# A change to a kernel

A Trainium2 kernel in Tile for eight cores. Each change is traced through the code before it is run; then its result is given, and at the end why.

## The inputs

From the reference program:

~~~python
kernel_name = 'mk_conv_preact_d4_conv_nchw32_r4_824ed0'
~~~

The reference program's inputs, by name, type and shape, before any split over the cores:

~~~text
x: bfloat16 [16, 32, 64, 64]
L0_conv_weights_r: bfloat16 [4, 32, 32, 8, 16]
L0_conv_weights_i: bfloat16 [4, 32, 32, 8, 16]
L1_conv_gain: bfloat16 [1, 6]
L2_conv_weight: bfloat16 [32, 32, 5, 5]
L3_conv_weights: bfloat16 [32, 32, 64, 64]
~~~

## The kernel

This version passes the check below. Parts that the changes do not touch are left out, as marked.

~~~python
import numpy as np
import ml_dtypes
from concourse import mybir
from concourse.libnrt import PhysicalAddress, get_dma_mask_from_physical, logical_to_physical_core_id
BF = mybir.dt.bfloat16
FP = mybir.dt.float32
ALU = mybir.AluOpType
ACT = mybir.ActivationFunctionType
AX = mybir.AxisListType
GROUPS = [list(range(8))]
ALL = ("core_a", "core_b", "hbm")
def input_shard_spec():
    return {
        "x": (ALL, None, None, None),
        "L0_conv_weights_r": (None, None, None, None, ALL),
        "L0_conv_weights_i": (None, None, None, None, ALL),
        "L3_conv_weights": (ALL, None, None, None),
    }
def make_consts():
    C, F = {}, {}
    n = np.arange(64)
    th = 2*np.pi*np.outer(n, n)/64
    cos, sin = np.cos(th), np.sin(th)
    e2 = np.eye(2)
    kxs = list(range(14)) + list(range(50, 64))
    def fwd(halves, extra, order, dc):
        blk = {"r": cos, "-r": -cos, "i": -sin, "-i": sin}
        cols = []
        for a in range(2):
            for k in zip(*halves):
                for kk in k:
                    cols += [blk[order[a][0]][kk], blk[order[a][1]][kk]]
        if extra is not None:
            for a in range(2):
                cols += [blk[order[a][0]][extra], blk[order[a][1]][extra]]
        m = np.array(cols).T
        w = m.shape[1] + (2 if dc else 0)
        out = np.zeros((2, 64, 2, w))
        for p in range(2):
            out[p, :, p, :m.shape[1]] = m
            if dc:
                out[p, :, p, -1] = 0.5
                out[1-p, :, p, -1] = -0.5
        return out.reshape(128, 2*w)
# ... lines 45 to 60 left out
    def fin(cr, ci):
        K = cr.shape[0]
        out = np.zeros((2, 2, 2, 2, K, 2, 64))
        for gb in range(2):
            for p in range(2):
                out[0, gb, gb, p, :, p] = cr
                out[1, gb, gb, p, :, p] = ci
        return np.concatenate(list(out.reshape(4, 4*K, 128)), 1)
# ... lines 69 to 90 left out
    C["sob"] = np.tile(np.concatenate([sm, df], 1)/32, (2, 1))
# ... lines 92 to 119 left out
    P, NB = 8, 6
# ... lines 121 to 130 left out
    F["mw"] = np.repeat(np.tile(np.transpose(wk, (2, 0, 1)), (8, 1, 1)), 2, 0).reshape(128, 48)
    F["hf"] = np.repeat(np.tile(0.5*hk.T, (8, 1)), 2, 0)
# ... lines 133 to 135 left out
    F["bm"] = np.tile(np.eye(2), (64, 1))
    F["avf"] = np.full((128, 128), 1/8192)
    C["b2n"] = -np.sqrt(8)*C["b2"]
    F["sob1"] = np.tile(-C["sob"].sum(0, keepdims=True), (128, 1))
    return C, F
FIRST = ("f0", "avg", "c0", "s0", "c0z", "on0", "fk", "ones")
SECOND = ("k1", "k2", "ident", "e0r", "e0i", "g0")
def kernel(tc, ins, outs):
    nc = tc.nc
    x, out = ins["x"], outs[0]
    C, F = make_consts()
    V, S, T, G = nc.vector, nc.scalar, nc.tensor, nc.gpsimd
    with tc.sbuf_pool(name="sb", bufs=1) as sb, \
# ... lines 149 to 151 left out
        mm, tp = T.matmul, T.transpose
        pid = nc.partition_id()
        def ps():
            return pp.tile([128, 512], FP, name="ps", tag="ps")
        def psb():
            return pp.tile([128, 1024], BF, name="ps", tag="ps")
        def psk():
            return pk.tile([128, 512], FP, name="pk", tag="pk")
        turn = [0]
        def evac(o, i):
            turn[0] += 1
            if turn[0] % 2:
                V.tensor_copy(o, i)
            else:
                S.copy(o, i)
        x0 = sb.tile([128, 16, 2, 64], BF, name="x0")
# ... lines 168 to 171 left out
        K = {}
        def load_consts(names, tag, eng):
# ... lines 174 to 180 left out
            t = sb.tile([128, arr.shape[1]], BF, name="cs_" + tag)
# ... lines 182 to 189 left out
        ft = sb.tile([128, fp.shape[1]], FP, name="cs_f")
        nc.sync.dma_start(out=ft[:], in_=fd[:, :])
        Q, MW, HF, GM, SG = ft[:, 0:128], ft[:, 128:176], ft[:, 176:184], ft[:, 184:200], ft[:, 200:201]
        SOB1 = ft[:, 332:460]
        BM, AVF, SG2 = ft[:, 201:203], ft[:, 203:331], ft[:, 331:332]
        W0 = sb.tile([128, 2, 2, 32, 16], BF, name="W0")
# ... lines 196 to 202 left out
        Wk = sb.tile([128, 32, 2, 64], BF, name="Wk")
# ... lines 204 to 209 left out
        V2 = sb.tile([128, 32, 8, 5], BF, name="V2")
        G.memset(V2[:], 0.0)
        gn = sb.tile([128, 6], BF, name="gn")
        nc.sync.dma_start(out=gn[:], in_=ins["L1_conv_gain"][0:1, :].to_broadcast([128, 6]))
        def late_loads():
            load_consts(tuple(n for n in C if n not in FIRST + SECOND), "c", nc.scalar)
            cw = ins["L2_conv_weight"].rearrange("o c u v -> c o (u v)")
            for hr in range(4):
                nc.scalar.dma_start(
                    out=V2[32 * hr:32 * hr + 32, :, hr:hr + 5, :].rearrange("c o u v -> c o (u v)"), in_=cw)
        wu = sb.tile([128, 512], BF, name="wu")
        V.memset(wu[:], 0.0)
        wq = sb.tile([128, 1], FP, name="wq")
        S.activation(wq[:], wu[:, 0:1], ACT.Sqrt)
        def busy(n):
            p = psk()
            for _ in range(n):
                mm(p[:], lhsT=wu[:, 0:128], rhs=wu[:], start=True, stop=True)
        W0c = sb.tile([128, 14, 2, 2, 32], BF, name="W0c")
        KB = sb.tile([128, 16, 8, 2, 2, 8, 4], BF, name="KB", tag="big")
        KN = sb.tile([128, 8, 2, 2, 8, 4], BF, name="KN")
# ... lines 231 to 234 left out
        def relay0():
            for bd, lo, n in ((0, 0, 6), (1, 6, 8)):
                o = W0c[:, lo:lo + n].rearrange("p k y v o -> p v o k y")
                i = W0[:, bd, :, :, 0:2 * n].rearrange("p v o (k y) -> p v o k y", y=2)
                V.tensor_scalar(o[:, 0], i[:, 0], SG, None, ALU.mult)
                V.tensor_copy(o[:, 1], i[:, 1])
        Ks = sb.tile([128, 8, 17, 8, 4], BF, name="Ks")
        G.memset(Ks[64:128, :, 16].rearrange("p s w o -> p s (w o)"), 0.0)
        X3 = sb.tile([128, 8, 2, 17, 8], BF, name="X3")
        G.memset(X3[64:128, :, :, 16], 0.0)
        kturn = [0]
        def kevac(o, i, eng):
            kturn[0] += 1
            if eng == "V" or (eng is None and kturn[0] % 2):
                V.tensor_copy(o, i)
            else:
                S.copy(o, i)
        YK = sb.tile([128, 2, 132, 32], BF, name="YK", tag="k17")
        def kgen():
# ... lines 254 to 259 left out
            for kp in range(17):
                p = psk()
                m = 128 if kp < 16 else 64
                for a in range(2):
                    for i, n in ((0, "k1"), (1, "k2")):
                        col = 64 * i + 4 * kp if kp < 16 else 128 + 2 * i
                        mm(p[0:m, a * 128:(a + 1) * 128], lhsT=YK[:, a, col:col + m // 32].rearrange("p k c -> p (k c)"),
                           rhs=K[n], start=i == 0, stop=i == 1)
# ... lines 268 to 272 left out
        kit = kgen()
        next(kit)
        def ksteps(n, eng=None):
            for _ in range(n):
                kit.send(eng)
        def a2a(dst, src):
            with tc.collective(replica_groups=GROUPS, shared_outs=[dst[:]], sems=1) as cc:
                (recv,) = cc.sems
                cc.remote_dma_broadcast_einops(dst[:], src[:], remote_sem=recv, rearrange="R p S f -> S p R f")
                cc.wait_inc(recv, 16, acquire=[dst[:]])
        def rstd(name, mean, e2, n, eps=1e-5):
            v = sb.tile([128, n], FP, name=name + "_v")
            V.tensor_tensor(v[:], mean, mean, ALU.mult)
            V.scalar_tensor_tensor(v[:], e2, eps, v[:], ALU.add, ALU.subtract)
            r = sb.tile([128, n], FP, name=name + "_r")
            S.activation(r[:], v[:], ACT.Sqrt)
            V.reciprocal(r[:], r[:])
            return r
        bw = lambda t: t.rearrange("p g (b w) -> p g b w", b=2)
        out_r = {}
        def rstd_c(name, ms):
            t = sb.tile([128, 4, 16], FP, name=name + "_t")
            V.tensor_tensor(t[:].rearrange("p (k b) g -> p k b g", k=2), ms[:].rearrange("p (k g b) -> p k b g", g=16, b=2),
                            GM.unsqueeze(1).unsqueeze(1).to_broadcast([128, 2, 2, 16]), ALU.mult)
            yield
            s = sb.tile([128, 4], FP, name=name + "_sel")
            V.tensor_reduce(s[:], t[:], AX.X, ALU.add)
            yield
            out_r[name] = rstd(name, s[:, 0:2], s[:, 2:4], 2)
        def stats_w(name, xt, sq):
            p = ps()
            for k, t in enumerate((xt, sq)):
                for hb in range(16):
                    mm(p[:, 2 * k:2 * k + 2], lhsT=t[:, 4 * hb:4 * hb + 4].rearrange("p h c -> p (h c)"),
                             rhs=K["on2"], start=hb == 0, stop=hb == 15)
            s = sb.tile([128, 4], FP, name=name + "_s")
            V.tensor_copy(s[:], p[:, 0:4])
            p2 = ps()
            mm(p2[:, 0:4], lhsT=Q, rhs=s[:], start=True, stop=True)
            ms = sb.tile([128, 4], FP, name=name + "_ms")
            V.tensor_copy(ms[:], p2[:, 0:4])
            return ms
        def stats1(p, xt, sq, gs):
            for k, t in enumerate((xt, sq)):
                for g in gs:
                    mm(p[:, 16 * k + g:16 * k + g + 1], lhsT=t[:, g], rhs=K["ones"], start=True, stop=True)
        x0f = x0[:].rearrange("p g b w -> p g (b w)")
        busy(10)
        sq0 = sb.tile([128, 16, 128], BF, name="sq0", tag="sq")
        Y0 = sb.tile([128, 114, 32], BF, name="Y0", tag="Y")
        pst = ps()
        def fwd(Y, xt, f, w, gs, eng):
            for g in gs:
                p = ps()
                mm(p[:, 0:2 * w], lhsT=xt[:, g], rhs=f, start=True, stop=True)
                o, i = Y[:, :, 2 * g:2 * g + 2].rearrange("p k c -> p c k"), p[:, 0:2 * w].rearrange("p (c k) -> p c k", c=2)
                if eng[g] == "V":
                    V.tensor_copy(o, i)
                else:
                    S.copy(o, i)
        def stat_mm(k, t):
            tv = bw(t)
            for a in range(8):
                mm(pst[:, k * 256:(k + 1) * 256].rearrange("p (g b w) -> p g b w", g=16, b=2), lhsT=K["avg"],
                   rhs=tv[:, :, :, 8 * a:8 * a + 8], start=a == 0, stop=a == 7)
        e0 = "SVSVSSVSVSVSVSVS"
        V.tensor_tensor(sq0[:, 0:8], x0f[:, 0:8], x0f[:, 0:8], ALU.mult)
        fwd(Y0, x0f, K["f0"], 114, range(0, 8), e0)
        V.tensor_tensor(sq0[:, 8:16], x0f[:, 8:16], x0f[:, 8:16], ALU.mult)
        stat_mm(0, x0f)
        stat_mm(1, sq0[:])
        fwd(Y0, x0f, K["f0"], 114, range(8, 14), e0)
        ms0 = sb.tile([128, 64], FP, name="ms0")
        V.tensor_reduce(ms0[:], pst[:].rearrange("p (k w) -> p k w", w=8), AX.X, ALU.add)
        c0 = rstd_c("n0", ms0)
        next(c0)
        fwd(Y0, x0f, K["f0"], 114, range(14, 16), e0)
        for _ in c0:
            pass
        r0 = out_r["n0"]
        X0 = sb.tile([128, 8, 2, 14, 2], BF, name="X0")
        p = ps()
        pv = p[:, 0:448].rearrange("p (k b y) -> p k b y", b=2, y=16)
        def lhs(Y, col, n):
            return Y[:, col:col + n].rearrange("p k c -> p (k c)")
        for kp in range(14):
            o = pv[:, kp]
            if kp == 0:
                mm(o[0:64], lhsT=lhs(Y0, 0, 2), rhs=K["c0z"], start=True, stop=False)
                mm(o[0:64], lhsT=lhs(Y0, 112, 2), rhs=K["on0"], start=False, stop=False)
                mm(o[0:64], lhsT=lhs(Y0, 56, 2), rhs=K["s0"], start=False, stop=True)
                mm(o[64:128], lhsT=lhs(Y0, 2, 2), rhs=K["c0"], start=True, stop=False)
                mm(o[64:128], lhsT=lhs(Y0, 58, 2), rhs=K["s0"], start=False, stop=True)
            else:
                mm(o, lhsT=lhs(Y0, 4 * kp, 4), rhs=K["c0"], start=True, stop=False)
                mm(o, lhsT=lhs(Y0, 56 + 4 * kp, 4), rhs=K["s0"], start=False, stop=True)
        for b in range(2):
            V.tensor_scalar(X0[:, :, b].rearrange("p s k y -> p k s y"),
                            pv[:, :, b].rearrange("p k (s y) -> p k s y", y=2), r0[:, b:b + 1], None, ALU.mult)
        X0r = sb.tile([128, 8, 56], BF, name="X0r")
        a2a(X0r, X0[:].rearrange("p s b k y -> p s (b k y)"))
        ksteps(2)
        relay0()
        ksteps(10)
        late_loads()
        busy(1)
        xr = X0r[:].rearrange("p r (b k y) -> p (r b) k y", k=14, y=2)
        p = ps()
        pv0 = p[:, 0:448].rearrange("p (k y r) -> p k y r", k=14, y=2)
        w0v = W0c[:].rearrange("p k y v o -> p k y (v o)")
        for kp in range(14):
            for y in range(2):
                for hf in range(2):
                    lo = 64 * hf
                    mm(pv0[lo:lo + 64, kp, y],
                             lhsT=w0v[lo:lo + 64, kp, y],
                             rhs=xr[lo:lo + 64, :, kp, y], start=True, stop=True)
        P0 = sb.tile([128, 8, 2, 2, 14], BF, name="P0")
        for y in range(2):
            evac(P0[:, :, y].rearrange("p s b k -> p k s b"), pv0[:, :, y].rearrange("p k (s b) -> p k s b", b=2))
        D0 = sb.tile([128, 8, 56], BF, name="D0")
        a2a(D0, P0[:].rearrange("p s y b k -> p s (y b k)"))
        ksteps(12)
        busy(2)
        d0v = D0[:].rearrange("p r (z k) -> p (r z) k", k=14)
        T0 = sb.tile([32, 2, 32, 2, 14], BF, name="T0")
        t0w = T0[:].rearrange("p r o a k -> p a (r o) k")
        for k0 in range(0, 14, 7):
            p = psb()
            for kp in range(k0, k0 + 7):
                tp(p[0:32, (kp - k0) * 128:(kp - k0 + 1) * 128], d0v[:, :, kp], K["ident"])
# ... lines 404 to 406 left out
        Vs = sb.tile([112, 8, 2, 128], BF, name="Vs")
        t0f = T0[:].rearrange("p r o a k -> p r (o a k)")
        for q0 in range(0, 8, 2):
            p = ps()
            for j in range(2):
                for r, e in ((0, "e0r"), (1, "e0i")):
# ... lines 413 to 415 left out
        x1 = sb.tile([128, 16, 128], BF, name="x1")
        x0q = x0[:].rearrange("p (q a) b w -> p a q w b", a=2)
        x1q = x1[:].rearrange("p (q a) (w b) -> p a q w b", a=2, b=2)
        pst = ps()
        sq1 = sb.tile([128, 16, 128], BF, name="sq1", tag="sq")
        for gb in range(2):
            for qh in range(2):
                p = ps()
                for r in range(2):
                    mm(p[:], lhsT=K["g0"][0:112, (2 * r + gb) * 128:(2 * r + gb + 1) * 128],
                             rhs=Vs[:, 4 * qh:4 * qh + 4, r], start=r == 0, stop=r == 1)
                V.tensor_tensor(x1q[:, gb, 4 * qh:4 * qh + 4], p[:].rearrange("p (q w b) -> p q w b", b=2, w=64),
                                x0q[:, gb, 4 * qh:4 * qh + 4], ALU.add)
                gs = slice(8 * qh + gb, 8 * qh + gb + 7, 2)
                S.activation(sq1[:, gs], x1[:, gs], ACT.Square)
                if (gb, qh) != (0, 0):
                    stats1(pst, x1, sq1, last)
                ksteps(2, "S")
                last = range(8 * qh + gb, 8 * qh + gb + 7, 2)
        busy(1)
        stats1(pst, x1, sq1, last)
        ksteps(4, "S")
        mt = sb.tile([128, 6, 8], FP, name="mt")
        V.tensor_tensor(mt[:], MW.rearrange("p (n k) -> p n k", k=8), gn[:].unsqueeze(2).to_broadcast([128, 6, 8]), ALU.mult)
        m0 = sb.tile([128, 8], FP, name="m0")
        V.tensor_reduce(m0[:], mt[:].rearrange("p n k -> p k n"), AX.X, ALU.add)
        V.tensor_scalar(m0[:], m0[:], 0.0, None, ALU.max)
        m1 = sb.tile([128, 8], FP, name="m1")
        V.tensor_tensor(m1[:], m0[:], HF, ALU.mult)
        sm1 = sb.tile([128, 2, 16, 2], FP, name="sm1")
        V.tensor_tensor(sm1[:], pst[:, 0:32].rearrange("p (k g) -> p k g", k=2).unsqueeze(3).to_broadcast([128, 2, 16, 2]),
                        BM.unsqueeze(1).unsqueeze(1).to_broadcast([128, 2, 16, 2]), ALU.mult)
        p = ps()
        mm(p[:, 0:64], lhsT=AVF, rhs=sm1[:].rearrange("p k g b -> p (k g b)"), start=True, stop=True)
        ms1 = sb.tile([128, 64], FP, name="ms1")
        V.tensor_copy(ms1[:], p[:, 0:64])
        r1 = rstd("n1", ms1[:, 0:32], ms1[:, 32:64], 32)
        x1n = sb.tile([128, 16, 128], BF, name="x1n")
        wbv = lambda t, g, n: t[:, g:g + n].rearrange("p g (w b) -> p g w b", b=2)
        gb4 = lambda t, g, n: t[:, 2 * g:2 * g + 2 * n].rearrange("p (g b) -> p g b", b=2).unsqueeze(2).to_broadcast([128, n, 64, 2])
        def norm_v(g, n):
            V.tensor_tensor(wbv(x1n, g, n), wbv(x1, g, n), gb4(r1[:], g, n), ALU.mult)
        def norm_s(g):
            for b in range(2):
                k = 2 * g + b
                S.activation(x1n[:, g, b::2], x1[:, g, b::2], ACT.Copy, scale=r1[:, k:k + 1])
        pe = ps()
        norm_v(0, 2)
        norm_v(2, 2)
# ... lines 465 to 468 left out
            norm_s(g)
        mrb = sb.tile([128, 16, 2], FP, name="mrb")
        V.tensor_tensor(mrb[:], ms1[:, 0:32].rearrange("p (g b) -> p g b", b=2), r1[:].rearrange("p (g b) -> p g b", b=2), ALU.mult)
        V.tensor_tensor(mrb[:], mrb[:], BM.unsqueeze(1).to_broadcast([128, 16, 2]), ALU.mult)
        mrs = sb.tile([128, 1], FP, name="mrs")
        V.tensor_reduce(mrs[:], mrb[:].rearrange("p g b -> p (g b)"), AX.X, ALU.add)
        mrg = sb.tile([128, 16], FP, name="mrg")
        V.tensor_reduce(mrg[:], mrb[:], AX.X, ALU.add)
        mrh = sb.tile([128, 2, 16], BF, name="mrh")
        V.tensor_copy(mrh[:, 0], mrg[:])
        V.tensor_tensor(mrh[:, 1], mrg[:], mrh[:, 0], ALU.subtract)
        for n, g in enumerate((0, 1, 2, 3, 13, 4, 5, 6, 7, 14, 8, 9, 10, 15, 11, 12)):
            mm(pe[:, 0:128], lhsT=x1n[:, g], rhs=K["sob"], start=n == 0, stop=n == 15)
        xm = sb.tile([128, 128], BF, name="xm")
        V.scalar_tensor_tensor(xm[:], SOB1, mrs[:], pe[:, 0:128], ALU.mult, ALU.add)
        p = psk()
        mm(p[:, 0:64], lhsT=K["dw"], rhs=xm[:, 0:64], start=True, stop=True)
        mm(p[:, 64:128], lhsT=K["sw"], rhs=xm[:, 64:128], start=True, stop=True)
        p1 = []
        for g0 in range(0, 16, 4):
            q = ps()
            for j in range(4):
                mm(q[:, 128 * j:128 * j + 128], lhsT=x1n[:, g0 + j], rhs=K["b1"], start=True, stop=True)
            p1.append(q)
        A1 = sb.tile([128, 32, 64], BF, name="A1", tag="t1")
        def a1(k):
            S.copy(A1[:, 8 * k:8 * k + 8].rearrange("p c h -> p (c h)"), p1[k][:])
        ed = sb.tile([128, 128], FP, name="ed")
        S.activation(ed[:], p[:, 0:128], ACT.Square)
        a1(0)
        e2 = sb.tile([128, 64], FP, name="e2")
        V.scalar_tensor_tensor(e2[:], ed[:, 0:64], 1e-6, ed[:, 64:128], ALU.add, ALU.add)
        S.activation(e2[:], e2[:], ACT.Sqrt)
        a1(1)
        a1(2)
        a1(3)
        Sr = sb.tile([128, 8], FP, name="Sr")
        V.tensor_reduce(Sr[:], e2[:].rearrange("p (t a) -> p t a", a=8), AX.X, ALU.add)
        Srb = sb.tile([128, 8], BF, name="Srb")
        V.tensor_copy(Srb[:], Sr[:])
        Sx = sb.tile([128, 8, 8], BF, name="Sx")
        V.tensor_tensor(Sx[:], Srb[:].unsqueeze(2).to_broadcast([128, 8, 8]),
                        K["wtm"].unsqueeze(1).to_broadcast([128, 8, 8]), ALU.mult)
        p = psk()
        mm(p[:, 0:64], lhsT=K["bones"], rhs=Sx[:].rearrange("p a b -> p (a b)"), start=True, stop=True)
        mm(p[:, 64:72], lhsT=K["pavg"], rhs=Srb[:], start=True, stop=True)
        p2 = []
        A2 = sb.tile([128, 32, 64], BF, name="A2", tag="t2")
        for k in range(4):
            q = ps()
            mm(q[:], lhsT=K["b2"], rhs=A1[:, 8 * k:8 * k + 8], start=True, stop=False)
            for i in range(2):
                mm(q[:].rearrange("p (g z k) -> p g z k", g=4, k=8)[:, :, :, 0], lhsT=K["b2n"],
                   rhs=mrh[:, i, 4 * k:4 * k + 4].unsqueeze(2).to_broadcast([128, 4, 16]), start=False, stop=i == 1)
            p2.append(q)
        mx = sb.tile([128, 4], FP, name="mx")
        V.tensor_reduce(mx[:, 0:1], p[:, 0:64], AX.X, ALU.max)
        V.tensor_reduce(mx[:, 1:2], p[:, 0:64], AX.X, ALU.min)
        V.scalar_tensor_tensor(mx[:, 2:3], mx[:, 0:1], 1e-6, mx[:, 1:2], ALU.add, ALU.subtract)
        V.reciprocal(mx[:, 3:4], mx[:, 2:3])
        ee = sb.tile([128, 8], FP, name="ee")
        V.tensor_scalar(ee[:], p[:, 64:72], mx[:, 1:2], mx[:, 3:4], ALU.subtract, ALU.mult)
        Gm = sb.tile([128, 8, 8], FP, name="Gm")
        V.tensor_tensor(Gm[:], ee[:].unsqueeze(2).to_broadcast([128, 8, 8]), m1[:].unsqueeze(1).to_broadcast([128, 8, 8]), ALU.mult)
        V.tensor_tensor(Gm[:], Gm[:], m0[:].unsqueeze(1).to_broadcast([128, 8, 8]), ALU.add)
        gmf = Gm[:].rearrange("p a b -> p (a b)").unsqueeze(1).to_broadcast([128, 8, 64])
        for k in range(4):
            V.tensor_tensor(A2[:, 8 * k:8 * k + 8], p2[k][:].rearrange("p (c h) -> p c h", h=64), gmf, ALU.mult)
        A3 = sb.tile([128, 16, 128], BF, name="A3", tag="t3")
        for g0 in range(0, 16, 4):
            p = ps()
            for j in range(4):
                g = g0 + j
                mm(p[:, 128 * j:128 * j + 128], lhsT=A2[:, 2 * g:2 * g + 2].rearrange("p c h -> p (c h)"), rhs=K["b3"], start=True, stop=True)
            S.copy(A3[:, g0:g0 + 4].rearrange("p g m -> p (g m)"), p[:])
        sq2 = sb.tile([128, 64, 32], BF, name="sq2", tag="sq")
        x2 = sb.tile([128, 68, 32], BF, name="x2")
        for g0 in range(0, 16, 4):
            p = ps()
            for j in range(4):
                g = g0 + j
                mm(p[:, 128 * j:128 * j + 128], lhsT=A3[:, g], rhs=K["b4"], start=True, stop=False)
                mm(p[:, 128 * j:128 * j + 128], lhsT=x1[:, g], rhs=K["idp"], start=False, stop=True)
            (V.tensor_copy if g0 % 8 else S.copy)(x2[:, 1:65, 2 * g0:2 * g0 + 8].rearrange("p h (g c) -> p g h c", c=2),
                                                  p[:].rearrange("p (g h c) -> p g h c", g=4, c=2))
            xs = x2[:, 1:65, 2 * g0:2 * g0 + 8]
            V.tensor_tensor(sq2[:, :, 2 * g0:2 * g0 + 8], xs, xs, ALU.mult)
        for d, s_ in ((0, 2), (65, 63), (66, 62), (67, 3)):
            G.tensor_copy(x2[:, d], x2[:, s_])
        ms2 = stats_w("n2", x2[:, 1:65], sq2[:])
        ksteps(5, "S")
        r2 = rstd("n2", ms2[:, 0:2], ms2[:, 2:4], 2)
        nb2 = sb.tile([128, 2], FP, name="nb2")
        V.scalar_tensor_tensor(nb2[:], ms2[:, 0:2], -1.0, r2[:], ALU.mult, ALU.mult)
        X4 = sb.tile([128, 17, 68, 2], BF, name="X4")
        for i0 in range(0, 17, 3):
            n = min(3, 17 - i0)
            p = ps()
            for j in range(n):
                mm(p[:, 136 * j:136 * j + 136], lhsT=x2[:, 4 * (i0 + j):4 * (i0 + j) + 4].rearrange("p h c -> p (h c)"),
                         rhs=K["pad"], start=True, stop=True)
            pv = p[:, 0:136 * n].rearrange("p (i w b) -> p i w b", b=2, w=68)
            V.tensor_scalar(X4[:, i0:i0 + n, :, 0], pv[:, :, :, 0], r2[:, 0:1], nb2[:, 0:1], ALU.mult, ALU.add)
            S.activation(X4[:, i0:i0 + n, :, 1], pv[:, :, :, 1], ACT.Identity, bias=nb2[:, 1:2], scale=r2[:, 1:2])
        sq3 = sb.tile([128, 32, 64], BF, name="sq3", tag="sq")
        Kr = sb.tile([128, 8, 17, 8, 4], BF, name="Kr")
        Kx = sb.tile([128, 8, 17, 8, 4], BF, name="Kx")
        def k_exchange():
            a2a(Kr[:].rearrange("p r k w m -> p r (k w m)"), Ks[:].rearrange("p s k w a -> p s (k w a)"))
            for lo in range(0, 128, 64):
                for i in range(2):
                    nc.sync.dma_start(out=Kx[lo + 32 * i:lo + 32 * i + 32].rearrange("p r k w m -> p (r k w m)"),
                                      in_=Kr[lo + 32 - 32 * i:lo + 64 - 32 * i].rearrange("p r k w m -> p (r k w m)"))
        def krelay(v, k, n):
            src = Kx if v else Kr
            for hf in range(2):
                ph = slice(64 * hf, 64 * hf + 64)
                if k == 16:
                    if hf:
                        continue
                    o, i = KN[ph, :, hf, v].rearrange("p w r m -> p r w m"), src[ph, :, 16]
                else:
                    o = KB[ph, k:k + n, :, hf, v].rearrange("p k w r m -> p r (k w) m")
                    i = src[ph, :, k:k + n].rearrange("p r k w m -> p r (k w) m")
                if v:
                    V.tensor_scalar(o, i, SG2[ph], None, ALU.mult)
                else:
                    V.tensor_copy(o, i)
        x3 = sb.tile([128, 32, 64], BF, name="x3")
        for h0 in range(0, 16, 4):
            p = ps()
            pv = p[:].rearrange("p (o h r) -> p o h r", h=4, r=4)
            for j in range(4):
                n = 0
                for dib in range(2):
                    for v in range(5):
                        mm(pv[:, :, j], lhsT=X4[:, h0 + j + dib, 4 - v:68 - v].rearrange("p w b -> p (w b)"),
                                 rhs=V2[:, :, 4 - 4 * dib:8 - 4 * dib, v], start=n == 0, stop=n == 9)
                        n += 1
            if h0 == 0:
                ksteps(8)
                k_exchange()
            o = x3[:, :, 4 * h0:4 * h0 + 16]
            V.tensor_tensor(o, p[:].rearrange("p (o h) -> p o h", h=16),
                            x2[:, 1 + 4 * h0:17 + 4 * h0].rearrange("p h c -> p c h"), ALU.add)
            V.tensor_tensor(sq3[:, :, 4 * h0:4 * h0 + 16], o, o, ALU.mult)
            if h0 == 8:
                krelay(0, 16, 1)
                krelay(0, 0, 8)
                krelay(0, 8, 8)
        x3h = sb.tile([128, 16, 128], BF, name="x3h")
        for g0 in range(0, 16, 8):
            p = psb()
            for j in range(8):
                tp(p[:, 128 * j:128 * j + 128], x3[:, 2 * (g0 + j):2 * (g0 + j) + 2].rearrange("p c h -> p (c h)"), K["ident"])
            for j in range(0, 8, 4):
                (V.tensor_copy if j else S.copy)(x3h[:, g0 + j:g0 + j + 4].rearrange("p g m -> p (g m)"), p[:, 128 * j:128 * j + 512])
        pst = ps()
        for k, t in enumerate((x3, sq3)):
            for g in range(16):
                mm(pst[:, 32 * k + 2 * g:32 * k + 2 * g + 2], lhsT=t[:, 2 * g:2 * g + 2].rearrange("p c h -> p (c h)"),
                   rhs=K["on2"], start=True, stop=True)
        sm3 = sb.tile([128, 64], FP, name="sm3")
        ms3 = sb.tile([128, 64], FP, name="ms3")
        Y3 = sb.tile([128, 134, 32], BF, name="Y3", tag="Y")
        e3 = "SVSVSVSVSVSVSVSS"
        fwd(Y3, x3h, K["f3"], 134, range(0, 4), e3)
        V.tensor_copy(sm3[:], pst[:, 0:64])
        p3 = ps()
        mm(p3[:, 0:64], lhsT=AVF, rhs=sm3[:], start=True, stop=True)
        fwd(Y3, x3h, K["f3"], 134, range(4, 8), e3)
        V.tensor_copy(ms3[:], p3[:, 0:64])
        fwd(Y3, x3h, K["f3"], 134, range(8, 10), e3)
        c3 = rstd_c("n3", ms3)
        next(c3)
        fwd(Y3, x3h, K["f3"], 134, range(10, 12), e3)
        next(c3)
        fwd(Y3, x3h, K["f3"], 134, range(12, 16), e3)
        for _ in c3:
            pass
        r3 = out_r["n3"]
        for k0 in range(0, 17, 4):
            n = min(4, 17 - k0)
            p = ps()
            for j in range(n):
                kp = k0 + j
                o = p[:, 128 * j:128 * j + 128]
                if kp == 0:
                    mm(o[0:64], lhsT=lhs(Y3, 0, 2), rhs=K["c3z"], start=True, stop=False)
                    mm(o[0:64], lhsT=lhs(Y3, 132, 2), rhs=K["on3"], start=False, stop=False)
                    mm(o[0:64], lhsT=lhs(Y3, 64, 2), rhs=K["s3"], start=False, stop=True)
                    mm(o[64:128], lhsT=lhs(Y3, 2, 2), rhs=K["c3"], start=True, stop=False)
                    mm(o[64:128], lhsT=lhs(Y3, 66, 2), rhs=K["s3"], start=False, stop=True)
                elif kp == 16:
                    mm(o[0:64], lhsT=lhs(Y3, 128, 2), rhs=K["s3"], start=True, stop=False)
                    mm(o[0:64], lhsT=lhs(Y3, 130, 2), rhs=K["c3n"], start=False, stop=True)
                else:
                    mm(o, lhsT=lhs(Y3, 4 * kp, 4), rhs=K["c3"], start=True, stop=False)
                    mm(o, lhsT=lhs(Y3, 64 + 4 * kp, 4), rhs=K["s3"], start=False, stop=True)
            m = 64 if k0 == 16 else 128
            pv = p[0:m, 0:128 * n].rearrange("p (j b s k) -> p b s j k", b=2, s=8, k=8)
            V.tensor_scalar(X3[0:m, :, 0, k0:k0 + n], pv[:, 0], r3[0:m, 0:1], None, ALU.mult)
            S.activation(X3[0:m, :, 1, k0:k0 + n], pv[:, 1], ACT.Copy, scale=r3[0:m, 1:2])
        X3r = sb.tile([128, 8, 272], BF, name="X3r")
        a2a(X3r, X3[:].rearrange("p s b k w -> p s (b k w)"))
        krelay(1, 16, 1)
        for k in range(0, 16, 8):
            krelay(1, k, 8)
        busy(8)
        xr3 = X3r[:].rearrange("p r (b k w) -> p (r b) k w", k=17, w=8)
        kr3 = KB[:].rearrange("p k w a v r m -> p k w (a v r m)")
        P3 = sb.tile([128, 8, 8, 2, 16], BF, name="P3", tag="t2")
        for k0 in range(0, 16, 4):
            p = ps()
            pv = p[:].rearrange("p (k w r) -> p k w r", k=4, w=8)
            for j in range(4):
# ... lines 685 to 687 left out
                    if kp == 0:
                        mm(pv[:, j, w], lhsT=KN[:, w].rearrange("p a v r m -> p (a v r m)"), rhs=xr3[:, :, 16, w], start=False, stop=True)
            for j in range(4):
                evac(P3[:, :, :, :, k0 + j].rearrange("p s w b -> p w s b"), pv[:, j].rearrange("p w (s b) -> p w s b", b=2))
        D3 = sb.tile([128, 8, 256], BF, name="D3", tag="t3")
        a2a(D3, P3[:].rearrange("p s w b k -> p s (w b k)"))
        busy(2)
        xr = sb.tile([128, 4, 4, 128], BF, name="xr", tag="t1")
        for q in range(4):
            p = psb()
            for hl in range(4):
                tp(p[:, 128 * hl:128 * hl + 128], x3[:, 8 * q:8 * q + 8, hl::4].rearrange("p c h -> p (c h)"), K["ident"])
            evac(xr[:, q].rearrange("p l m -> p (l m)"), p[:, 0:512])
        busy(3)
        d3v = D3[:].rearrange("p r (z k) -> p (r z) k", k=16)
        T3 = sb.tile([128, 2, 32, 2, 16], BF, name="T3")
# ... lines 704 to 707 left out
            pv = p[:].rearrange("p (k a r o) -> p r a o k", a=2, o=32, r=2)
            for r in range(2):
                evac(T3[:, r, :, :, k0:k0 + 8].rearrange("p o a k -> p a o k"), pv[:, r])
        U3 = sb.tile([128, 8, 2, 128], BF, name="U3")
        t3f = T3[:].rearrange("p r o a k -> p r (o a k)")
        of = sb.tile([128, 4, 2, 4, 64], BF, name="of")
        pf = [None]
        def inverse(q, j):
            if j == 0:
                pf[0] = ps()
            p = ps()
            for r, e in ((0, "e3r"), (1, "e3i")):
                mm(p[:, 0:256], lhsT=t3f[:, r, 128 * (2 * q + j):128 * (2 * q + j) + 128], rhs=K[e], start=r == 0, stop=r == 1)
            S.copy(U3[:, 2 * q + j].rearrange("p r w -> p (r w)"), p[:, 0:256])
        def final(q, j):
            p = pf[0]
            for hl in range(4):
                for r in range(2):
                    mm(p[64 * j:64 * j + 64, 128 * hl:128 * hl + 128], lhsT=K["g3"][:, (4 * r + hl) * 64:(4 * r + hl) * 64 + 64],
                       rhs=U3[:, 2 * q + j, r], start=r == 0, stop=r == 1)
        def finish(q, lo, hi):
            V.tensor_tensor(of[lo:hi, q].rearrange("p b l w -> p l w b"),
                            pf[0][lo:hi].rearrange("p (l w b) -> p l w b", l=4, b=2),
                            xr[lo:hi, q].rearrange("p l (w b) -> p l w b", b=2), ALU.add)
        inverse(0, 0)
        final(0, 0)
        finish(0, 0, 64)
        inverse(0, 1)
        final(0, 1)
        finish(0, 64, 128)
        for q in range(1, 4):
            for j in range(2):
                inverse(q, j)
                final(q, j)
            finish(q, 0, 128)
        every = sb.tile([128, 4, 7, 512], BF, name="every", tag="big")
        ov = out.rearrange("b (q c) (h l) w -> q (c h) b (l w)", q=4, l=4)
        chunks = [(0, 0, 64), (0, 64, 128), (1, 0, 128), (2, 0, 128), (3, 0, 128)]
        with tc.collective(replica_groups=GROUPS, shared_outs=[every[:]], sems=5) as cc:
            for n, (q, lo, hi) in enumerate(chunks):
                for arm in tc.SwitchCoreId([mybir.EngineType.Pool], n=512):
                    rank = arm.logical % 8
                    base = arm.logical - rank
                    at = [logical_to_physical_core_id(base + r, arm.node_id_4) for r in range(8)]
                    if rank:
                        pa = PhysicalAddress.from_phys(at[0], node_id=arm.node_id_4)
                        cc.remote_dma(every[lo:hi, q, rank - 1], of[lo:hi, q].rearrange("p b l w -> p (b l w)"),
                                      remote_sem=cc.sems[n], pid=pa.pnc, routing_id=pa.rid,
                                      dma_engine_mask=get_dma_mask_from_physical(arm.pa.phys, at[0]))
                    else:
                        cc.wait_entry_barrier(synchronizes=[every[lo:hi, q]])
                        cc.wait_inc(cc.sems[n], sum(bin(get_dma_mask_from_physical(a, at[0])).count("1") for a in at[1:]),
                                    acquire=[every[lo:hi, q]])
                with tc.If(pid == 0):
                    nc.sync.dma_start(out=ov[q][lo:hi, 0:2], in_=of[lo:hi, q].rearrange("p b l w -> p b (l w)"))
                    nc.sync.dma_start(out=ov[q][lo:hi, 2:16], in_=every[lo:hi, q].rearrange("p r (b f) -> p (r b) f", b=2))
~~~

## The check

Each version is built for the chip and then run in the instruction-level simulator with its race detector on. The run must end, and the outputs must be finite and agree with the reference within bounds. A version can fail by a data race, a semaphore race, a deadlock, NaN or inf, wrong values, a read of memory that it has not written, or a refusal by the build. The simulator fills memory that was never written with NaN and refuses most reads of bytes that still belong to an earlier tile. Tile gives a tile its slot at its first write; tiles of one tag take their slots in the order in which the code first writes them, while other ready work may be reordered; a deadlock over slots is found when the kernel is built. The race detector takes semaphore waits and drains, with what follows from them, as order. Queue order serves between TensorE's matmuls and transposes, except in the row-tile case below; on another engine it does not order a compute instruction's write after an earlier compute instruction's read, whatever the distance. It also counts as data races, when nothing orders them, two engines on one PSUM bank and 32-partition quadrant, reads included; two matmuls from different row tiles of one tiling mode into one bank and quadrant; and two Pool instructions in which different Q7 cores both read or both write the same 16 partitions, the cores being counted from each operand's start partition. A wait on an engine's compute instruction covers its earlier compute instructions. Most reads of SBUF or PSUM bytes last written under another tensor's name are refused, padding included.

## Change 1, to the kernel above

~~~diff
--- before.py
+++ after.py
@@ -317,7 +317,7 @@
                 for g in gs:
                     mm(p[:, 16 * k + g:16 * k + g + 1], lhsT=t[:, g], rhs=K["ones"], start=True, stop=True)
         x0f = x0[:].rearrange("p g b w -> p g (b w)")
-        busy(10)
+        busy(7)
         sq0 = sb.tile([128, 16, 128], BF, name="sq0", tag="sq")
         Y0 = sb.tile([128, 114, 32], BF, name="Y0", tag="Y")
         pst = ps()
@@ -330,23 +330,25 @@
                     V.tensor_copy(o, i)
                 else:
                     S.copy(o, i)
-        def stat_mm(k, t):
+        def stat_mm(k, t, n):
             tv = bw(t)
-            for a in range(8):
+            for a in range(n, n + 2):
                 mm(pst[:, k * 256:(k + 1) * 256].rearrange("p (g b w) -> p g b w", g=16, b=2), lhsT=K["avg"],
                    rhs=tv[:, :, :, 8 * a:8 * a + 8], start=a == 0, stop=a == 7)
-        e0 = "SVSVSSVSVSVSVSVS"
-        V.tensor_tensor(sq0[:, 0:8], x0f[:, 0:8], x0f[:, 0:8], ALU.mult)
-        fwd(Y0, x0f, K["f0"], 114, range(0, 8), e0)
-        V.tensor_tensor(sq0[:, 8:16], x0f[:, 8:16], x0f[:, 8:16], ALU.mult)
-        stat_mm(0, x0f)
-        stat_mm(1, sq0[:])
-        fwd(Y0, x0f, K["f0"], 114, range(8, 14), e0)
+        e0 = "SSSVSVSVSVSVSVSS"
+        for h in (0, 8):
+            V.tensor_tensor(sq0[:, h:h + 8], x0f[:, h:h + 8], x0f[:, h:h + 8], ALU.mult)
+        for g in range(10):
+            fwd(Y0, x0f, K["f0"], 114, (g,), e0)
+            if g < 8:
+                stat_mm(g // 4, sq0[:] if g > 3 else x0f, g % 4 * 2)
         ms0 = sb.tile([128, 64], FP, name="ms0")
         V.tensor_reduce(ms0[:], pst[:].rearrange("p (k w) -> p k w", w=8), AX.X, ALU.add)
         c0 = rstd_c("n0", ms0)
-        next(c0)
-        fwd(Y0, x0f, K["f0"], 114, range(14, 16), e0)
+        for g in range(10, 16):
+            fwd(Y0, x0f, K["f0"], 114, (g,), e0)
+            if g in (11, 13):
+                next(c0)
         for _ in c0:
             pass
         r0 = out_r["n0"]
@@ -372,10 +374,10 @@
         X0r = sb.tile([128, 8, 56], BF, name="X0r")
         a2a(X0r, X0[:].rearrange("p s b k y -> p s (b k y)"))
         ksteps(2)
+        late_loads()
         relay0()
-        ksteps(10)
-        late_loads()
-        busy(1)
+        ksteps(5)
+        busy(3)
         xr = X0r[:].rearrange("p r (b k y) -> p (r b) k y", k=14, y=2)
         p = ps()
         pv0 = p[:, 0:448].rearrange("p (k y r) -> p k y r", k=14, y=2)
@@ -392,8 +394,11 @@
             evac(P0[:, :, y].rearrange("p s b k -> p k s b"), pv0[:, :, y].rearrange("p k (s b) -> p k s b", b=2))
         D0 = sb.tile([128, 8, 56], BF, name="D0")
         a2a(D0, P0[:].rearrange("p s y b k -> p s (y b k)"))
-        ksteps(12)
+        busy(3)
+        ksteps(5)
         busy(2)
+        ksteps(5)
+        busy(1)
         d0v = D0[:].rearrange("p r (z k) -> p (r z) k", k=14)
         T0 = sb.tile([32, 2, 32, 2, 14], BF, name="T0")
         t0w = T0[:].rearrange("p r o a k -> p a (r o) k")
@@ -430,11 +435,10 @@
                 S.activation(sq1[:, gs], x1[:, gs], ACT.Square)
                 if (gb, qh) != (0, 0):
                     stats1(pst, x1, sq1, last)
-                ksteps(2, "S")
+                ksteps(1, "S")
                 last = range(8 * qh + gb, 8 * qh + gb + 7, 2)
         busy(1)
         stats1(pst, x1, sq1, last)
-        ksteps(4, "S")
         mt = sb.tile([128, 6, 8], FP, name="mt")
         V.tensor_tensor(mt[:], MW.rearrange("p (n k) -> p n k", k=8), gn[:].unsqueeze(2).to_broadcast([128, 6, 8]), ALU.mult)
         m0 = sb.tile([128, 8], FP, name="m0")
@@ -447,6 +451,8 @@
                         BM.unsqueeze(1).unsqueeze(1).to_broadcast([128, 2, 16, 2]), ALU.mult)
         p = ps()
         mm(p[:, 0:64], lhsT=AVF, rhs=sm1[:].rearrange("p k g b -> p (k g b)"), start=True, stop=True)
+        ksteps(3, "S")
+        busy(4)
         ms1 = sb.tile([128, 64], FP, name="ms1")
         V.tensor_copy(ms1[:], p[:, 0:64])
         r1 = rstd("n1", ms1[:, 0:32], ms1[:, 32:64], 32)
@@ -472,15 +478,15 @@
         V.tensor_tensor(mrb[:], mrb[:], BM.unsqueeze(1).to_broadcast([128, 16, 2]), ALU.mult)
         mrs = sb.tile([128, 1], FP, name="mrs")
         V.tensor_reduce(mrs[:], mrb[:].rearrange("p g b -> p (g b)"), AX.X, ALU.add)
+        for n, g in enumerate((0, 1, 2, 3, 13, 4, 5, 6, 7, 14, 8, 9, 10, 15, 11, 12)):
+            mm(pe[:, 0:128], lhsT=x1n[:, g], rhs=K["sob"], start=n == 0, stop=n == 15)
+        xm = sb.tile([128, 128], BF, name="xm")
+        V.scalar_tensor_tensor(xm[:], SOB1, mrs[:], pe[:, 0:128], ALU.mult, ALU.add)
         mrg = sb.tile([128, 16], FP, name="mrg")
         V.tensor_reduce(mrg[:], mrb[:], AX.X, ALU.add)
         mrh = sb.tile([128, 2, 16], BF, name="mrh")
         V.tensor_copy(mrh[:, 0], mrg[:])
         V.tensor_tensor(mrh[:, 1], mrg[:], mrh[:, 0], ALU.subtract)
-        for n, g in enumerate((0, 1, 2, 3, 13, 4, 5, 6, 7, 14, 8, 9, 10, 15, 11, 12)):
-            mm(pe[:, 0:128], lhsT=x1n[:, g], rhs=K["sob"], start=n == 0, stop=n == 15)
-        xm = sb.tile([128, 128], BF, name="xm")
-        V.scalar_tensor_tensor(xm[:], SOB1, mrs[:], pe[:, 0:128], ALU.mult, ALU.add)
         p = psk()
         mm(p[:, 0:64], lhsT=K["dw"], rhs=xm[:, 0:64], start=True, stop=True)
         mm(p[:, 64:128], lhsT=K["sw"], rhs=xm[:, 64:128], start=True, stop=True)
@@ -521,6 +527,11 @@
                 mm(q[:].rearrange("p (g z k) -> p g z k", g=4, k=8)[:, :, :, 0], lhsT=K["b2n"],
                    rhs=mrh[:, i, 4 * k:4 * k + 4].unsqueeze(2).to_broadcast([128, 4, 16]), start=False, stop=i == 1)
             p2.append(q)
+        A2r = sb.tile([128, 16, 64], BF, name="A2r")
+        for k in range(2):
+            S.copy(A2r[:, 8 * k:8 * k + 8].rearrange("p c h -> p (c h)"), p2[2 + k][:])
+        ksteps(2, "S")
+        busy(4)
         mx = sb.tile([128, 4], FP, name="mx")
         V.tensor_reduce(mx[:, 0:1], p[:, 0:64], AX.X, ALU.max)
         V.tensor_reduce(mx[:, 1:2], p[:, 0:64], AX.X, ALU.min)
@@ -555,8 +566,9 @@
             V.tensor_tensor(sq2[:, :, 2 * g0:2 * g0 + 8], xs, xs, ALU.mult)
         for d, s_ in ((0, 2), (65, 63), (66, 62), (67, 3)):
             G.tensor_copy(x2[:, d], x2[:, s_])
+        ksteps(5, "S")
         ms2 = stats_w("n2", x2[:, 1:65], sq2[:])
-        ksteps(5, "S")
+        busy(2)
         r2 = rstd("n2", ms2[:, 0:2], ms2[:, 2:4], 2)
         nb2 = sb.tile([128, 2], FP, name="nb2")
         V.scalar_tensor_tensor(nb2[:], ms2[:, 0:2], -1.0, r2[:], ALU.mult, ALU.mult)
@@ -570,6 +582,7 @@
             pv = p[:, 0:136 * n].rearrange("p (i w b) -> p i w b", b=2, w=68)
             V.tensor_scalar(X4[:, i0:i0 + n, :, 0], pv[:, :, :, 0], r2[:, 0:1], nb2[:, 0:1], ALU.mult, ALU.add)
             S.activation(X4[:, i0:i0 + n, :, 1], pv[:, :, :, 1], ACT.Identity, bias=nb2[:, 1:2], scale=r2[:, 1:2])
+        ksteps(3, "S")
         sq3 = sb.tile([128, 32, 64], BF, name="sq3", tag="sq")
         Kr = sb.tile([128, 8, 17, 8, 4], BF, name="Kr")
         Kx = sb.tile([128, 8, 17, 8, 4], BF, name="Kx")
@@ -593,7 +606,7 @@
                 if v:
                     V.tensor_scalar(o, i, SG2[ph], None, ALU.mult)
                 else:
-                    V.tensor_copy(o, i)
+                    G.tensor_copy(o, i)
         x3 = sb.tile([128, 32, 64], BF, name="x3")
         for h0 in range(0, 16, 4):
             p = ps()
@@ -605,14 +618,15 @@
                         mm(pv[:, :, j], lhsT=X4[:, h0 + j + dib, 4 - v:68 - v].rearrange("p w b -> p (w b)"),
                                  rhs=V2[:, :, 4 - 4 * dib:8 - 4 * dib, v], start=n == 0, stop=n == 9)
                         n += 1
-            if h0 == 0:
-                ksteps(8)
+            if h0 < 8:
+                ksteps(7)
+            if h0 == 4:
                 k_exchange()
             o = x3[:, :, 4 * h0:4 * h0 + 16]
             V.tensor_tensor(o, p[:].rearrange("p (o h) -> p o h", h=16),
                             x2[:, 1 + 4 * h0:17 + 4 * h0].rearrange("p h c -> p c h"), ALU.add)
             V.tensor_tensor(sq3[:, :, 4 * h0:4 * h0 + 16], o, o, ALU.mult)
-            if h0 == 8:
+            if h0 == 4:
                 krelay(0, 16, 1)
                 krelay(0, 0, 8)
                 krelay(0, 8, 8)
@@ -623,6 +637,7 @@
                 tp(p[:, 128 * j:128 * j + 128], x3[:, 2 * (g0 + j):2 * (g0 + j) + 2].rearrange("p c h -> p (c h)"), K["ident"])
             for j in range(0, 8, 4):
                 (V.tensor_copy if j else S.copy)(x3h[:, g0 + j:g0 + j + 4].rearrange("p g m -> p (g m)"), p[:, 128 * j:128 * j + 512])
+        busy(2)
         pst = ps()
         for k, t in enumerate((x3, sq3)):
             for g in range(16):
@@ -632,18 +647,22 @@
         ms3 = sb.tile([128, 64], FP, name="ms3")
         Y3 = sb.tile([128, 134, 32], BF, name="Y3", tag="Y")
         e3 = "SVSVSVSVSVSVSVSS"
-        fwd(Y3, x3h, K["f3"], 134, range(0, 4), e3)
+        fwd(Y3, x3h, K["f3"], 134, range(0, 2), e3)
         V.tensor_copy(sm3[:], pst[:, 0:64])
+        busy(1)
+        fwd(Y3, x3h, K["f3"], 134, range(2, 6), e3)
         p3 = ps()
         mm(p3[:, 0:64], lhsT=AVF, rhs=sm3[:], start=True, stop=True)
-        fwd(Y3, x3h, K["f3"], 134, range(4, 8), e3)
+        busy(1)
+        fwd(Y3, x3h, K["f3"], 134, range(6, 8), e3)
         V.tensor_copy(ms3[:], p3[:, 0:64])
-        fwd(Y3, x3h, K["f3"], 134, range(8, 10), e3)
         c3 = rstd_c("n3", ms3)
-        next(c3)
-        fwd(Y3, x3h, K["f3"], 134, range(10, 12), e3)
-        next(c3)
-        fwd(Y3, x3h, K["f3"], 134, range(12, 16), e3)
+        for g in range(8, 16):
+            fwd(Y3, x3h, K["f3"], 134, (g,), e3)
+            if g in (9, 11):
+                next(c3)
+            if g in (9, 13):
+                busy(1)
         for _ in c3:
             pass
         r3 = out_r["n3"]
@@ -691,7 +710,7 @@
                 evac(P3[:, :, :, :, k0 + j].rearrange("p s w b -> p w s b"), pv[:, j].rearrange("p w (s b) -> p w s b", b=2))
         D3 = sb.tile([128, 8, 256], BF, name="D3", tag="t3")
         a2a(D3, P3[:].rearrange("p s w b k -> p s (w b k)"))
-        busy(2)
+        busy(4)
         xr = sb.tile([128, 4, 4, 128], BF, name="xr", tag="t1")
         for q in range(4):
             p = psb()
@@ -711,35 +730,36 @@
         U3 = sb.tile([128, 8, 2, 128], BF, name="U3")
         t3f = T3[:].rearrange("p r o a k -> p r (o a k)")
         of = sb.tile([128, 4, 2, 4, 64], BF, name="of")
-        pf = [None]
-        def inverse(q, j):
+        pf = [None] * 4
+        def inverse(n):
+            q, j = divmod(n, 2)
             if j == 0:
-                pf[0] = ps()
-            p = ps()
+                pf[q] = ps()
+            p = psk()
             for r, e in ((0, "e3r"), (1, "e3i")):
-                mm(p[:, 0:256], lhsT=t3f[:, r, 128 * (2 * q + j):128 * (2 * q + j) + 128], rhs=K[e], start=r == 0, stop=r == 1)
-            S.copy(U3[:, 2 * q + j].rearrange("p r w -> p (r w)"), p[:, 0:256])
-        def final(q, j):
-            p = pf[0]
+                mm(p[:, 0:256], lhsT=t3f[:, r, 128 * n:128 * n + 128], rhs=K[e], start=r == 0, stop=r == 1)
+            S.copy(U3[:, n].rearrange("p r w -> p (r w)"), p[:, 0:256])
+        def final(n):
+            q, j = divmod(n, 2)
+            p = pf[q]
             for hl in range(4):
                 for r in range(2):
                     mm(p[64 * j:64 * j + 64, 128 * hl:128 * hl + 128], lhsT=K["g3"][:, (4 * r + hl) * 64:(4 * r + hl) * 64 + 64],
-                       rhs=U3[:, 2 * q + j, r], start=r == 0, stop=r == 1)
+                       rhs=U3[:, n, r], start=r == 0, stop=r == 1)
         def finish(q, lo, hi):
             V.tensor_tensor(of[lo:hi, q].rearrange("p b l w -> p l w b"),
-                            pf[0][lo:hi].rearrange("p (l w b) -> p l w b", l=4, b=2),
+                            pf[q][lo:hi].rearrange("p (l w b) -> p l w b", l=4, b=2),
                             xr[lo:hi, q].rearrange("p l (w b) -> p l w b", b=2), ALU.add)
-        inverse(0, 0)
-        final(0, 0)
-        finish(0, 0, 64)
-        inverse(0, 1)
-        final(0, 1)
-        finish(0, 64, 128)
-        for q in range(1, 4):
-            for j in range(2):
-                inverse(q, j)
-                final(q, j)
-            finish(q, 0, 128)
+        inverse(0)
+        inverse(1)
+        for n in range(8):
+            final(n)
+            if n < 6:
+                inverse(n + 2)
+            if n < 2:
+                finish(0, 64 * n, 64 * n + 64)
+            elif n % 2:
+                finish(n // 2, 0, 128)
         every = sb.tile([128, 4, 7, 512], BF, name="every", tag="big")
         ov = out.rearrange("b (q c) (h l) w -> q (c h) b (l w)", q=4, l=4)
         chunks = [(0, 0, 64), (0, 64, 128), (1, 0, 128), (2, 0, 128), (3, 0, 128)]
~~~

### Trace

1. Hunks in order.
   - `busy(10)` becomes 7 (PE, pk tag).
   - `stat_mm` is split in pairs and interleaved with `fwd` (pst bank); `e0` is changed and the `next(c0)` calls move.
   - `late_loads` moves before `relay0`; `ksteps(10)` becomes 5.
   - `ksteps(12)` becomes 5+5, with `busy` calls.
   - The loop's `ksteps(2,"S")` becomes 1, and `ksteps(4,"S")` is removed.
   - `ksteps(3,"S")` and `busy(4)` are added before `ms1`.
   - The sob matmuls and `xm` move before `mrg` and `mrh`.
   - `A2r` (2048 B per partition) is new, with `ksteps(2,"S")` and `busy(4)`.
   - `ksteps(5,"S")` moves before `stats_w`; `busy(2)` is added.
   - `ksteps(3,"S")` is added after X4.
   - The `v=0` branch of `krelay` goes from V to Pool.
   - `ksteps(8)` at h0=0 becomes 7 at h0=0 and 4; `k_exchange` and `krelay(0,..)` run at h0=4.
   - `fwd(Y3)` is re-split, with `busy` calls.
   - The inverse/final tail is pipelined through psk and `pf[q]`.

2. Statistics. `stat_mm(g // 4, ..., g % 4 * 2)`: g=0 gives k=0, a=0,1; g=3 gives a=6,7; g=4 gives k=1, a=0,1; g=7 gives a=6,7. Could the second group's `start` break the first? It clears the bank's bits, but k=0 already had its last add at g=3, and the PSUM page says data stays. Both `sq0` halves are written before the loop, so `sq0` is complete at g=4. `e0` has 16 letters. `rstd_c` has two yields: `next` at g=11 and 13, and the drain builds `out_r["n0"]`. All values are kept.

3. `late_loads` before `relay0`. `relay0` reads `W0` and `SG` and writes `W0c`; the loads write other constants and V2. Nothing is read earlier than written.

4. `kgen` advances only through `kit.send(eng)` in `ksteps`, after one `next(kit)`. Does the new distribution still finish it?
   - Before: 2 + 10 + 12 + 4·2 + 4 + 5 + 8 = 49.
   - After: 2 + 5 + 5 + 5 + 4·1 + 3 + 2 + 5 + 3 + 7 + 7. Running: 2, 7, 12, 17, 21, 24, 26, 31, 34, 41, 48. That is 48 sends.
   - The removed and added lines account for it: −5, −2, −4, −4, +3, +2, 0, +3, +6 = −1. Left-out lines are the same in both versions, so any send hidden there does not alter the difference.

5. What does the 49th send do? The body is partly left out. The printed part has `for kp in range(17)`, one psk tile per trip, and YK has 32 columns in its last dimension, so 32 column steps plus 17 kp steps would make 49. For 49 sends to run without StopIteration, the generator needs at least 50 yields counting the one `next` reaches, which suits one priming yield and one yield after each of 49 units of work. On that reading the last send is kp=16: its matmuls into `p[0:m]` with m=64 and the evacuation to Ks. An idle tail that already takes in the 49th send would make the loss harmless; the lines that would show one are left out, and nothing printed shows slack.

6. Consequence under step 5. `k_exchange` at h0=4 follows the last `ksteps(7)`. Its `a2a` sends `Ks[:].rearrange("p s k w a -> p s (k w a)")`, all 17 columns and 128 partitions. Column 16 is written on partitions 64 to 127 by `G.memset(Ks[64:128, :, 16]...)`; partitions 0 to 63 of that column come only from kp=16. After 48 sends, kp 0 to 15 are done, and `Ks[0:64, :, 16]` has no writer. No later `ksteps` exists. `krelay(0, 16, 1)` then takes `src[ph, :, 16]` into KN, and the kp==0 matmul consumes `KN[:, w]`, so the bytes also reach the result.

7. A2 area. `A2r` is written from `p2[2]` and `p2[3]` and read by nobody. ACT and DVE read the same banks; Tile serialises two engines on one bank. Could psk lock up? `p` (bones/pavg) is live while two ksteps and a `busy` claim psk tiles. Its readers `mx` and `ee` are DVE work that needs only `p`, whose matmuls were issued earlier, so they can run and free the slot. That closes the cycle question.

8. The `xm` move. `mrs` is computed before the sob matmuls, and `mrh` is still written before the `b2n` matmuls read it. Fine.

9. Pool copy. `G.tensor_copy(o, i)` has SBUF operands on both sides, bf16, the same four-dimension patterns as before. Do Q7 cores clash? Operands start at 0 or 64, with hf=0 on partitions 0–63 and hf=1 on 64–127, and the k ranges 0–7, 8–15 and 16 are disjoint. So no two of these copies write or read the same 16 partitions with different cores. The earlier clear of the off-diagonal KB and KN blocks lies in left-out lines 231 to 234; its shape cannot be judged. `Kr` arrives by collective with `acquire`, and the new copy's dependence is Tile's to track.

10. `fwd(Y3)`: ranges 0–1, 2–5, 6–7, 8–15 cover 16 groups; `sm3` is written before `p3`'s matmul, `ms3` before `rstd_c`; the two `next` calls fall at g=9 and 11. Nothing is lost.

11. Tail. `inverse(0)` and `inverse(1)` write U3[0], U3[1]; n=0 runs `final(0)`, `inverse(2)` (allocates pf[1]), `finish(0,0,64)`; n=3 runs `final(3)`, `inverse(5)`, `finish(1,0,128)`; n=7 runs `final(7)` and `finish(3,0,128)`. Each U3 index is written before its `final`, and all of `of` is written before the gather.

12. Weighing. The one defect on the printed lines is the missing 49th send. It is decided while the code is traced, so no schedule avoids it. The forecast is that kp=16 never runs and the exchange reads `Ks[0:64, :, 16]`, never written. NaN in the output would be the later form of the same fault. The remaining doubt is an idle tail in the unseen lines of `kgen`.

Verdict before the run: it reads memory that it has not written, or goes out of bounds (chance of passing: 13 in 100).

### Result

The version read memory that it had not written, or went out of bounds.

~~~text
concourse.bass_interp.WorkerFailure: Worker process crashed during simulation: 1 (exit code 1)
Worker 1 raised RuntimeError: Attempt to read data for sbuf tensor Ks_156 (id: 19) accessed memory that's partially uninitialized
~~~

## Trying a fix

Steps 4 to 6 found this fault: `Ks_156`, partially uninitialized on worker 1, is `Ks`, sent by `k_exchange` after 48 sends, not 49. A repair must supply the lost send before the exchange; the `h0` = 4 call is the last such place and leaves the earlier spread alone.

~~~diff
--- before.py
+++ after.py
@@ -620,5 +620,5 @@
                         n += 1
             if h0 < 8:
-                ksteps(7)
+                ksteps(7 + h0 // 4)
             if h0 == 4:
                 k_exchange()
~~~

The two calls now give 7 and 8, so 49 sends precede the exchange, the number that the passing version ran without exhausting the generator. The extra step claims one more psk tile while a ps tile is live, as the old `ksteps(8)` did. The crash may have hidden a second fault, most likely in the relay copies moved to Pool or in the new tail; their partitions and order look sound on the printed lines. Chance of passing: 87 in 100.

The patched version passed the check.

The run confirms that one more send before `k_exchange()` suffices, and the rest of the change passed with it; the patched version was not run on a chip. The patch cures the fault and adds no order beyond the extra step; it gives up only the even split of 7 and 7. Another step in `ksteps(3, "S")` after `X4` would likely serve as well. That `kp` = 16 was the lost step rests on left-out lines of `kgen`.

## Why change 1 failed

The check refuses most reads of SBUF bytes that were never written. After the one `next(kit)`, `kgen` advances only when `ksteps` sends to it, so every send that `Ks` needs has to be made before `k_exchange()` is traced. Before the change, 2 + 10 + 12 + 8 + 4 + 5 + 8 = 49 sends stood there and protected the read.

A chip would be harmed (not run): whatever stood in the unwritten bytes would be sent, taken by `krelay` into `KN` or `KB`, and multiplied into the result. Nothing in the printed code would replace it.

The trace in hindsight. Step 4 decided it, and its recount of 48 against 49 holds. Step 6 reached the tensor and its printed reader, the `a2a` in `k_exchange`. Step 5 fitted the count to left-out lines of `kgen`; the runs bear out that the 49th send is needed, since 49 passed and 48 failed, and so settle the doubt that step 12 left about an idle tail. They do not show how many yields `kgen` has beyond the 50 reached by one `next` and 49 sends. That column 16 is the unwritten part, in steps 5 and 6, remains likely: the message does not say which bytes are missing.

To carry over. When a change redistributes the steps of a hand-driven generator, add up every `send` made before its output is consumed and compare that sum with the passing version's.
